# A change to a kernel

A Trainium2 kernel in raw Bass. Each change is traced through the code before it is run; then its result is given, and at the end why.

## The inputs

The reference program's inputs, by name, type and shape:

~~~text
x: float32 [8192, 128]
adj: int32 [8192, 8192]
L1_gnn_W: float32 [128, 128]
L1_gnn_a: float32 [256, 1]
L2_gnn_W: float32 [128, 128]
L2_gnn_a: float32 [256, 1]
L3_gnn_W: float32 [128, 128]
L3_gnn_a: float32 [256]
~~~

## The kernel

This version passes the check below. Parts that the changes do not touch are left out, as marked.

~~~python
from contextlib import ExitStack
import concourse.bass as bass
from concourse import mybir
F32 = mybir.dt.float32
BF16 = mybir.dt.bfloat16
FP8 = mybir.dt.float8e4
I32 = mybir.dt.int32
U32 = mybir.dt.uint32
U8 = mybir.dt.uint8
U16 = mybir.dt.uint16
ALU = mybir.AluOpType
ACT = mybir.ActivationFunctionType
AXX = mybir.AxisListType.X
P = 128
N = 8192
F = 128
T = N // P
WORD = 16
WPG = P // WORD
COLS = 2 * WPG
NW = N // WORD
EXPONENT = 0x7F800000
MORE = 8
DEEP = 4
SLOTS = 24
SIZES = (12, 3, 2, 2, 5)
GROUPS = len(SIZES)
FIRST = [sum(SIZES[:g]) for g in range(GROUPS)]
SURE = 2
HALF = SLOTS // 2
LATER = 2
SRT = (SLOTS + 7) // 8 * 8
CI = 512
NC = N // CI
TC = CI // P
STORE_AT = (0, 1, 3, 5)
STORES = TC * len(STORE_AT)
TRB = 8
PIECES = 4
PW = N // PIECES
HT = PW // P // TRB
COUNT_AT = {2: (0, 1), 3: (2,), 4: (3,), 5: (4,), 6: (5,), 7: (6, 7)}
BIG = 3.0e38
EPS = 1e-5
THR = 1e-4
TINY = 1e-30
QJ = T // 4
SPREAD_AT = 51
THETA_AT = 56
RATIO_AT = 8
CHAIN = 2
LN_EXP = "natural_log_exp_and_others"
STEPS_SET = "sigmoid_and_others"
WR = 8
AR = 4
AHEAD_AT = 1
LAG = 4
STEEP = 2.0 ** 30
EXPO_AT = 50
XW_AT = 36
NORM = 8
BEHIND = 4
GXP = 8
def hold(eng, sem, value):
    eng.wait_ge(sem, value)
    if not isinstance(value, int):
        eng.sem_inc(SPARE[0], 1)
SPARE = []
SEMS = []
class Phase:
    def __init__(self, nc):
        self.nc, self.all = nc, []
    def __enter__(self):
        SEMS[:] = [self.take]
        return self
    def take(self, name):
        self.all.append(self.nc.alloc_semaphore(name=name))
        return self.all[-1]
    def __exit__(self, *_):
        self.nc.all_engine_barrier()
        self.nc.clear_and_free_semaphores(self.all)
        self.nc.all_engine_barrier()
class Steps:
    def __init__(self, eng, sem, base=0):
        self.eng, self.sem, self.base, self.n = eng, sem, base, 0
    def did(self, ins):
        self.n += 1
        ins.then_inc(self.sem, 1)
    def settle(self):
        if self.base + self.n > 0:
            self.eng.wait_ge(self.sem, self.base + self.n)
    def do(self, ins):
        self.did(ins)
        self.settle()
class Tally:
    def __init__(self, eng, sem, start=0):
        self.eng, self.sem, self.n = eng, sem, 0
        self.reg = eng.alloc_register(f"tally_{sem.name}")
        eng.reg_mov(self.reg, start)
    def wait(self, n=1):
        self.eng.reg_add(self.reg, self.reg, n)
        hold(self.eng, self.sem, self.reg)
    def did(self, ins):
        self.n += 1
        ins.then_inc(self.sem, 1)
    def settle(self):
        n, self.n = self.n, 0
        self.wait(n)
    def do(self, ins):
        self.did(ins)
        self.settle()
def neighbour_max(nc, x, adj, mask_t, x_ext, nm, deg, consts):
    ident_b, ident, powers, code_no, firsts, found, due = consts
    with ExitStack() as ctx:
        sb = lambda n, s, d: ctx.enter_context(nc.sbuf_tensor(n, s, d))
# ... lines 116 to 119 left out
        top = sb("top", [P, 2, CI], F32)
# ... lines 121 to 130 left out
        base = sb("base", [P, SRT], I32)
# ... lines 132 to 134 left out
        need = sb("need", [P, 2, 4], BF16)
# ... lines 136 to 140 left out
        tp = [ctx.enter_context(nc.psum_tensor(f"tp{i}", [P, TRB, P], BF16)) for i in range(2)]
        tally = ctx.enter_context(nc.psum_tensor("tally", [P, T, COLS], F32))
        first_ps = ctx.enter_context(nc.psum_tensor("first_ps", [P, 2, CI], F32))
        sums = ctx.enter_context(nc.psum_tensor("sums", [P, 2, CI], F32))
        cnt, code_ps, before = tally[:, :, COLS - 1], tally[:, :, 0:WPG], tally[:, :, WPG:COLS - 1]
# ... lines 146 to 190 left out
        FJ = 32
# ... lines 192 to 215 left out
        def _(pool):
# ... lines 217 to 226 left out
            def gather(k, first, number, done):
                for s in range(first, first + number):
                    pool.indirect_dma_start(ring[:, s, :], None, x_ext,
                                            bass.IndirectOffsetOnAxis(ap=idx[:, k, s:s + 1], axis=0)).then_inc(done, 16)
            def report():
                extra.wait(0)
                blanks.wait(0)
                pool.sem_inc(rest_ready, 1)
            def tile(t, k, paced=True):
                def follow(part):
                    if paced:
                        hold(pool, transposed, t * 8 + LATER * 8 + part)
# ... lines 239 to 266 left out
            pool.wait_ge(missed_ready, 1)
            nc.gpsimd.partition_all_reduce(missed_all[:, :], missed[:, :], P, bass.bass_isa.ReduceOp.max).then_inc(missed_shared, 1)
        @block.scalar
        def _(act):
            act.sem_inc(evacuated, 2)
            def lone_pair(p, b):
                hold(act, first_made, p + 1)
                nc.scalar.activation(lone[:, b, :, :], first_ps[:, :, :], ACT.Relu, saturate=False).then_inc(lone_made, 1)
            def phase(t, q, k, turn=True, needs=True, pairs=None, quad=None):
                for e in range(8):
                    if turn:
# ... lines 278 to 290 left out
            def store(quad, piece):
                if piece == 0:
                    act.wait_ge(evacuated, 2 + (quad + 1) * TC * 8)
                g = T // STORES
                rows = mask_t[quad, :, piece * g * CI:(piece + 1) * g * CI]
                act.dma_start(rows, stage[:, quad % 2, piece * g:(piece + 1) * g, :].rearrange("p a b -> p (a b)").bitcast(U8)).then_inc(stage_out[quad % 2], 16)
# ... lines 297 to 309 left out
        def _(pe):
            pe.wait_ge(split, 5)
            def turn(t, e):
                if e % HT == 0:
                    hold(pe, adj_in[e // HT], (t + 1) * 16)
                pe.wait_ge(evacuated, t * 8 + e + 1)
                for i in range(TRB):
                    j = (e * TRB + i) * P
                    last = nc.tensor.transpose(tp[e % 2][:, i, :], low_half[:, j // PW, j % PW:j % PW + P], ident_b[:, :])
                last.then_inc(transposed, 1)
            def rows_in_need(s, k, turns):
                hold(pe, evacuated, (s + 2) * 8 + 2 if turns else T * 8 + 2)
                hold(pe, need_made, s + 1)
                nc.tensor.matmul(need_ps, ones[:, :], need[:, k % 2, :], start=True, stop=True).then_inc(need_summed, 1)
            def count(q, k, e):
                for g in range(e * TRB, (e + 1) * TRB):
                    last = nc.tensor.matmul(tally[:, g, :], stage[:, q, g, k * P:(k + 1) * P], powers[:, :], start=True, stop=True)
                return last
            def firsts_of(p, q, n):
                hold(pe, lone_made, p)
                for a in range(2):
                    last = nc.tensor.matmul(first_ps[:, a, :], firsts[:, :], stage[:, q, 2 * n + a, :], start=True, stop=True)
                last.then_inc(first_made, 1)
            def sum_pair(p, b, n):
                hold(pe, lone_made, p + 1)
                hold(pe, sums_used, p + 1)
                for a in range(2):
                    for part_ in range(3):
                        last = nc.tensor.matmul(sums[:, a, :], xs[:, part_, 2 * n + a, :], lone[:, b, a, :], start=(part_ == 0), stop=(part_ == 2))
                last.then_inc(sums_ready, 1)
            def turn_top(quad):
                hold(pe, top_merged, quad + 1)
                for k in range(TC):
                    last = nc.tensor.transpose(turned_ps[:, k * P:(k + 1) * P], merged[:, k * P:(k + 1) * P], ident[:, :])
                last.then_inc(top_turned, 1)
            def phase(t, q, k, turns=True, needs=True, quad=None, tops=True):
                for e in range(8):
                    if turns:
# ... lines 348 to 395 left out
        def _(dve):
# ... lines 397 to 412 left out
            def pair(p, n):
                hold(dve, sums_ready, p + 1)
                if n == 0:
                    nc.vector.tensor_copy(top[:, :, :], sums[:, :, :]).then_inc(sums_used, 1)
                else:
                    nc.vector.tensor_tensor(out=top[:, :, :], in0=top[:, :, :], in1=sums[:, :, :], op=ALU.max).then_inc(sums_used, 1)
            def larger(to, first, second, number):
                tree.settle()
                return nc.vector.tensor_tensor(out=ring[:, to:to + number, :], in0=ring[:, first:first + number, :],
                                               in1=ring[:, second:second + number, :], op=ALU.max)
            def into(s, first, second):
                tree.settle()
                one = lambda i: nm[:, bass.ds(s, 1), :] if i is None else ring[:, i:i + 1, :]
                return nc.vector.tensor_tensor(out=nm[:, bass.ds(s, 1), :], in0=one(first), in1=one(second), op=ALU.max)
            def merge(quad):
                hold(dve, sums_used, (quad + 1) * (T // 2) + 1)
                nc.vector.tensor_tensor(out=merged[:, :], in0=top[:, 0, :], in1=top[:, 1, :], op=ALU.max).then_inc(top_merged, 1)
            def take_top(quad):
                hold(dve, top_turned, quad + 1)
                tiles = nm[:, bass.ds(quad * TC, TC), :].rearrange("p k f -> p (k f)")
                nc.vector.tensor_tensor(out=tiles, in0=tiles, in1=turned_ps, op=ALU.max).then_inc(top_used, 1)
            def phase(t, k, extracts=True, finishes=True, quad=None, tops=True):
                s = t - 1
                old = t - 3
                h = HALF
                tops = tops and quad is not None and k == 0
                def bits(ap):
                    return ap.bitcast(I32)
                def step(e):
                    if quad is not None:
                        pair(quad * 32 + 8 * k + e, 8 * k + e)
# ... lines 444 to 565 left out
            steps.do(nc.vector.tensor_tensor(out=due[:, :], in0=due[:, :], in1=lowest[:, :], op=ALU.max))
            nc.vector.tensor_reduce(missed[:, :], due[:, :], axis=AXX, op=ALU.max).then_inc(missed_ready, 1)
            dve.wait_ge(missed_shared, 1)
            nc.vector.tensor_copy(flag[:, :], missed_all[:, :]).then_inc(flag_ready, 1)
# ... lines 570 to 573 left out
            with dve.If(more != 0):
# ... lines 575 to 577 left out
                with dve.Fori(0, T) as t:
# ... lines 579 to 584 left out
                    with dve.Fori(0, chunks) as s:
# ... lines 586 to 590 left out
                        hold(dve, fb_step, n + 1)
                        nc.vector.tensor_reduce(ring[:, 1, :], tmp.rearrange("p (j f) -> p f j", f=F), axis=AXX, op=ALU.max).then_inc(fb_step, 1)
                        hold(dve, fb_step, n + 2)
                        nc.vector.tensor_tensor(out=ring[:, 0, :], in0=ring[:, 0, :], in1=ring[:, 1, :], op=ALU.max).then_inc(fb_step, 1)
                        hold(dve, fb_step, n + 3)
                    nc.vector.tensor_copy(nm[:, bass.ds(t, 1), :].rearrange("p o f -> p (o f)"), ring[:, 0, :]).then_inc(fb_adj_used, 1)
                    hold(dve, fb_adj_used, t + 2)
def first_norm(nc, x, X, deg, has, stats):
    with ExitStack() as ctx:
        sem = SEMS[0]
        bn = ctx.enter_context(nc.sbuf_tensor("bn0", [P, T, 6], F32))
        xin = ctx.enter_context(nc.sbuf_tensor("xin", [P, T, F], F32))
        x_in, step, bn_done, ag_done = sem("x_again"), sem("step0"), sem("bn_done"), sem("ag_done")
        block = ctx.enter_context(nc.Block())
        @block.sync
        def _(sp):
            sp.dma_start(xin[:, :, :], x.rearrange("(t p) f -> p t f", p=P)).then_inc(x_in, 16)
        @block.vector
        def _(dve):
            s = Steps(dve, step)
            s.do(nc.vector.tensor_scalar(has[:, :], deg[:, :], 1.0, None, ALU.min))
            s.do(nc.vector.tensor_tensor(out=X[:, :, :], in0=X[:, :, :], in1=has[:, :].unsqueeze(2).to_broadcast([P, T, F]), op=ALU.mult))
            dve.wait_ge(x_in, 16)
            s.do(nc.vector.tensor_tensor(out=X[:, :, :], in0=X[:, :, :], in1=xin[:, :, :], op=ALU.add))
            for t in range(T):
                nc.vector.bn_stats(bn[:, t, :], X[:, t, :]).then_inc(bn_done, 1)
            dve.wait_ge(bn_done, T)
            for t in range(T):
                nc.vector.bn_aggr(stats[:, t, :], bn[:, t, :]).then_inc(ag_done, 1)
            dve.wait_ge(ag_done, T)
def attention_layer(nc, layer, W, a_src, a_dst, mask_t, X, has, stats, rstd, ident, lastrow, nhd, dest, out=None):
    cut, fresh = layer == 1, layer <= 2
    with ExitStack() as ctx:
        sb = lambda n, s, d: ctx.enter_context(nc.sbuf_tensor(f"{n}_{layer}", s, d))
        names = [0]
        def sem(n):
            names[0] += 1
            return SEMS[0](f"{n}_{layer}")
        XT = sb("XT", [P, N], F32)
        GX = sb("GX", [P, T, F], F32)
        Wn = sb("Wn", [P, F], F32)
        WT = sb("WT", [P, F], F32)
        Wa = None if cut else sb("Wa", [P, F + 1], F32)
        A3 = sb("A3", [P, 3], F32)
        U3 = sb("U3", [P, 3], F32)
        Urep = sb("Urep", [P, P], F32)
        sdh = sb("sdh", [P, T, 3], F32)
        dm = sb("dm", [P, 2], F32)
        D = sb("D", [P, 2], F32)
        nb = sb("nb", [P, 3], F32)
        E = sb("E", [P, T], F32)
        G = sb("G", [P, T], F32)
        zc = sb("zc", [P, 1], F32)
        mrow = sb("mrow", [1, F + 1], F32)
        cm = None if cut else sb("cm", [P, P], F32)
        if cut:
            steep = sb("steep", [P, 1], F32)
            offset = sb("offset", [P, T], F32)
            lift = sb("lift", [P, P], BF16)
            three = sb("three", [P, P], BF16)
            ident16 = sb("ident16", [P, P], BF16)
            zcol = sb("zcol", [P, T], F32)
            qcol = sb("qcol", [P, T], F32)
            qz = sb("qz", [P, T + TC, 2], F32)
            colparts = sb("colparts", [P, T + TC, 3], BF16)
        bn = sb("bn", [P, TC, 6], F32)
        mv = sb("mv", [P, TC, 2], F32)
        rs = sb("rs", [P, TC], F32)
        epsc = sb("epsc", [P, 1], F32)
        banks = [ctx.enter_context(nc.psum_tensor(f"bank{i}_{layer}", [P, 512], F32)) for i in range(8)]
        m = sb("m", [P, 2, T, CI], FP8)
        mask_in = [[sem(f"mask_in{b}{k}") for k in range(4)] for b in range(2)]
        def load_mask(sp, c, b, k):
            src = mask_t[bass.ds(c, 1), :, :].rearrange("c p (t n) -> p (c t) n", n=CI)
            sp.dma_start(m[:, b, k * QJ:(k + 1) * QJ, :].bitcast(U8), src[:, k * QJ:(k + 1) * QJ, :]).then_inc(mask_in[b][k], 16)
        with ExitStack() as pctx:
            psem = lambda n: SEMS[0](f"{n}_{layer}")
            if cut:
                B = pctx.enter_context(nc.sbuf_tensor("B_1", [P, T], F32))
                low = pctx.enter_context(nc.sbuf_tensor("low_1", [P, 1], F32))
                rest = pctx.enter_context(nc.sbuf_tensor("rest_1", [P, T], F32))
            w_in, step, eps_made, rstd_made = psem("w_in"), psem("prep_step"), psem("eps_made"), psem("rstd_made")
            x_ready, tr, ev = psem("x_ready"), psem("tr"), psem("ev")
            wt_ps, wt_sb, u_ps, u_sb = psem("wt_ps"), psem("wt_sb"), psem("u_ps"), psem("u_sb")
            cm_sb, wa_ps = psem("cm_sb"), psem("wa_ps")
            sd_ps, dm_sb, d_all, nb_sb, egb = psem("sd_ps"), psem("dm_sb"), psem("d_all"), psem("nb_sb"), psem("egb")
            mean_sb, mean_ps = psem("mean_sb"), psem("mean_ps")
            block = pctx.enter_context(nc.Block())
            NG = T // 4
            @block.sync
            def _(sp):
                sp.dma_start(Wn[:, :], W).then_inc(w_in, 16)
                sp.dma_start(A3[:, 0:1], a_src).then_inc(w_in, 16)
                sp.dma_start(A3[:, 1:2], a_dst).then_inc(w_in, 16)
                for b in range(2):
                    for k in range(4):
                        load_mask(sp, b, b, k)
            @block.gpsimd
            def _(pool):
                pool.wait_ge(dm_sb, 1)
                nc.gpsimd.partition_all_reduce(D[:, 0:1 + cut], dm[:, 0:1 + cut], P, bass.bass_isa.ReduceOp.max).then_inc(d_all, 1)
            @block.tensor
            def _(pe):
                def weights():
                    pe.wait_ge(w_in, 48)
                    nc.tensor.transpose(banks[4][:, 0:P], Wn[:, :], ident[:, :]).then_inc(wt_ps, 1)
                    pe.wait_ge(wt_sb, 2)
                    nc.tensor.matmul(banks[5][:, 0:3], WT[:, :], A3[:, :], start=True, stop=True).then_inc(u_ps, 1)
                    if not cut:
                        pe.wait_ge(cm_sb, 1)
                        nc.tensor.matmul(banks[7][:, 0:F], cm[:, :], Wn[:, :], start=True, stop=True).then_inc(wa_ps, 1)
                    pe.wait_ge(u_sb, 2)
                def scores(g):
                    pe.wait_ge(ev, g + 1)
                    for t in range(4 * g, 4 * g + 4):
                        last = nc.tensor.matmul(banks[6][:, 3 * t:3 * t + 3], XT[:, t * P:(t + 1) * P], U3[:, :], start=True, stop=True)
                    return last
                for g in range(NG):
# ... lines 709 to 712 left out
                    for k in range(4):
                        last = nc.tensor.transpose(banks[g % 4][:, k * P:(k + 1) * P], X[:, 4 * g + k, :], ident[:, :])
                    last.then_inc(tr, 1)
                    if g == BEHIND - 1:
# ... lines 717 to 722 left out
                if not cut:
                    pe.wait_ge(mean_sb, 1)
                    nc.tensor.matmul(banks[4][0:1, 0:F], zc[:, :], Wn[:, :], start=True, stop=True).then_inc(mean_ps, 1)
            @block.scalar
            def _(act):
# ... lines 728 to 733 left out
                for g in range(NG):
                    act.wait_ge(tr, g + 1)
                    nc.scalar.activation(XT[:, g * CI:(g + 1) * CI], banks[g % 4][:, :], ACT.Copy).then_inc(ev, 1)
                act.wait_ge(nb_sb, 1)
                nc.scalar.activation(E[:, :], sdh[:, :, 1], ACT.Exp, bias=nb[:, 0:1], scale=0.8).then_inc(egb, 1)
                nc.scalar.activation(G[:, :], sdh[:, :, 1], ACT.Exp, bias=nb[:, 1:2], scale=0.2).then_inc(egb, 1)
                if cut:
                    nc.scalar.activation(B[:, :], sdh[:, :, 1], ACT.Exp, bias=nb[:, 2:3]).then_inc(egb, 1)
                    nc.scalar.activation(qcol[:, :], zcol[:, :], ACT.Exp, scale=-0.8).then_inc(egb, 1)
            @block.vector
            def _(dve):
# ... lines 745 to 748 left out
                nc.vector.memset(epsc[:, :], EPS).then_inc(eps_made, 1)
                nc.vector.memset(A3[:, 2:3], 1.0).then_inc(wt_sb, 1)
                if fresh:
                    dve.wait_ge(rstd_made, 2)
                    for g in range(T // NORM):
                        at = slice(g * NORM, (g + 1) * NORM)
                        wide = lambda ap: ap.unsqueeze(2).to_broadcast([P, NORM, F])
                        s.do(nc.vector.tensor_tensor(out=X[:, at, :], in0=X[:, at, :], in1=wide(stats[:, at, 0]), op=ALU.subtract))
                        nc.vector.tensor_tensor(out=X[:, at, :], in0=X[:, at, :], in1=wide(rstd[:, at]), op=ALU.mult).then_inc(x_ready, 1)
                dve.wait_ge(wt_ps, 1)
                nc.vector.tensor_copy(WT[:, :], banks[4][:, 0:P]).then_inc(wt_sb, 1)
                dve.wait_ge(u_ps, 1)
                nc.vector.tensor_copy(U3[:, :], banks[5][:, 0:3]).then_inc(u_sb, 1)
                dve.wait_ge(u_sb, 1)
                nc.vector.tensor_copy(Urep[:, :], U3[:, 0:1].to_broadcast([P, P])).then_inc(u_sb, 1)
                if not cut:
                    dve.wait_ge(wa_ps, 1)
# ... lines 766 to 774 left out
                if cut:
# ... lines 776 to 778 left out
                    s.do(nc.vector.tensor_tensor(out=dm[:, 1:2], in0=dm[:, 1:2], in1=low[:, :], op=ALU.max))
                nc.vector.tensor_reduce(dm[:, 0:1], sdh[:, :, 1], axis=AXX, op=ALU.max).then_inc(dm_sb, 1)
                dve.wait_ge(d_all, 1)
                for k, r in enumerate((-0.8, -0.2, -1.0)):
                    s.did(nc.vector.tensor_scalar(nb[:, k:k + 1], D[:, 0:1], r, None, ALU.mult))
                if cut:
                    s.did(nc.vector.tensor_scalar(zcol[:, :], sdh[:, :, 0], D[:, 0:1], 0.0, ALU.add, ALU.max))
                s.settle()
                dve.sem_inc(nb_sb, 1)
                dve.wait_ge(egb, 4 if cut else 2)
                if cut:
                    s.do(nc.vector.tensor_scalar(steep[:, :], D[:, 1:2], 2.5 / STEEP, TINY, ALU.mult, ALU.add))
                    s.do(nc.vector.reciprocal(steep[:, :], steep[:, :]))
                    s.do(nc.vector.tensor_scalar(offset[:, :], sdh[:, :, 1], steep[:, 0:1], -STEEP, ALU.mult, ALU.add))
                    s.did(nc.vector.tensor_scalar(lift[:, :], ident[:, :], STEEP, None, ALU.mult))
                    s.did(nc.vector.tensor_copy(ident16[:, :], ident[:, :]))
# ... lines 795 to 798 left out
                    s.did(nc.vector.tensor_scalar(qz[:, 0:T, 0], qcol[:, :], THR, None, ALU.mult))
                    s.did(nc.vector.tensor_scalar(qz[:, 0:T, 1], zcol[:, :], -4.0, None, ALU.mult))
                    s.do(nc.vector.tensor_scalar(rest[:, :], sdh[:, :, 0], steep[:, 0:1], None, ALU.mult))
                    for k in range(3):
                        s.do(nc.vector.tensor_copy(colparts[:, 0:T, k], rest[:, :]))
                        if k < 2:
                            s.do(nc.vector.tensor_tensor(out=rest[:, :], in0=rest[:, :], in1=colparts[:, 0:T, k], op=ALU.subtract))
                    s.settle()
                    v = sdh[:, :, 2]
                    s.do(nc.vector.tensor_scalar(v, v, 0.0, None, ALU.not_equal))
                    s.did(nc.vector.tensor_tensor(out=G[:, :], in0=G[:, :], in1=v, op=ALU.mult))
                    s.did(nc.vector.tensor_tensor(out=B[:, :], in0=B[:, :], in1=v, op=ALU.mult))
                    s.settle()
                if cut:
                    s.do(nc.vector.memset(dest["tiny"][:, :], TINY))
                    s.do(nc.vector.memset(dest["kg"][:, :, :], 0.0))
                    s.do(nc.vector.memset(dest["km"][:, :, :], 0.0))
                    for src, at, out in ((B, 0, "km"), (G, 3, "km")):
                        s.do(nc.vector.tensor_copy(rest[:, :], src[:, :]))
                        for k in range(3):
                            part = dest[out][:, :, at + k]
                            s.do(nc.vector.tensor_copy(part, rest[:, :]))
                            s.do(nc.vector.tensor_tensor(out=rest[:, :], in0=rest[:, :], in1=part, op=ALU.subtract))
                    s.do(nc.vector.tensor_copy(dest["kg"][:, :, 0:3], dest["km"][:, :, 0:3]))
                    s.do(nc.vector.tensor_scalar(dest["kg"][:, :, 3:6], dest["km"][:, :, 3:6], -1.0, None, ALU.mult))
                    s.do(nc.vector.memset(dest["km"][:, :, 0:3], 0.0))
                    s.do(nc.vector.tensor_copy(dest["km"][:, :, 6], v))
                else:
                    dve.wait_ge(mean_ps, 1)
                    s.did(nc.vector.tensor_copy(mrow[0:1, 0:F], banks[4][0:1, 0:F]))
                    s.did(nc.vector.memset(mrow[0:1, F:F + 1], 1.0))
                s.settle()
        w = sb("w", [P, WR, CI], F32)
        qb = sb("q", [P, 2, CI], F32)
        num = sb("num", [P, CI], F32)
        hp = sb("hp", [P, TC, F], F32)
        ex = num[:, :].rearrange("p (k f) -> p k f", f=F) if cut else sb("ex", [P, TC, F], F32)[:, :, :]
        rd = sb("rd", [P, TC], F32)
        z = None if cut else sb("z", [P, 2, CI], F32)
        nhc = None if cut else sb("nhc", [1, 2, CI], F32)
        z_ps, z_made, nh_in = sem("z_ps"), sem("z_made"), [sem("nh_in0"), sem("nh_in1")]
        if cut:
            above = sb("above", [P, AR, CI], FP8)
            u = sb("u", [P, 4, CI], FP8)
            den7 = sb("den7", [P, CI], F32)
            parts = sb("parts", [P, CI], BF16)
            now = sb("now", [P, TC, 3], BF16)
            xt = sb("xt", [P, CI], F32)
            den3 = sb("den3", [P, TC, 3], F32)
            den = sb("den", [P, TC], F32)
            logs = sb("logs", [P, TC], F32)
            over = sb("over", [P, TC], F32)
            rowq = sb("rowq", [P, TC, 2], F32)
            bsum = sb("bsum", [P, TC], F32)
            part8 = sb("part8", [P, TC], F32)
            rowq_made, bsum_made, over_made = sem("rowq_made"), sem("bsum_made"), sem("over_made")
            limit = sb("limit", [P, TC], F32)
            safe = sb("safe", [P, TC], F32)
            tiny = dest["tiny"]
            ratio = sb("ratio", [P, 2, TC], F32)
            theta = sb("theta", [P, 2, CI], F32)
        x_normed, out_written, gx_made, mv_made, rs_made = sem("x_normed"), sem("out_written"), sem("gx_made"), sem("mv_made"), sem("rs_made")
        q_ready, q_used, w_made, w_used = sem("q_ready"), sem("q_used"), sem("w_made"), sem("w_used")
        num_ready, num_used, acc_done = sem("num_ready"), sem("num_used"), sem("acc_done")
        post_ps, post_step, post_used, ex_done, mn_done = sem("post_ps"), sem("post_step"), sem("post_used"), sem("ex_done"), sem("mn_done")
        if cut:
            den_clear, parts_turned, parts_made, lifted, den_made, g_made, g_used, u_made, den_sb, den_turned, den_taken, chain, ln_done, limit_made, theta_turned, th_done, ratio_made, xt_made, xw_made, now_made = (
                sem(n) for n in ("den_clear", "parts_turned", "parts_made", "lifted", "den_made", "g_made", "g_used", "u_made", "den_sb", "den_turned", "den_taken", "chain", "ln_done", "limit_made", "theta_turned", "th_done", "ratio_made", "xt_made", "xw_made", "now_made"))
        block = ctx.enter_context(nc.Block())
        acc = banks[0:2]
        hb = banks[2:4]
        lift_ps = (banks[3], banks[7])
        xw = banks[6]
        den_ps = banks[6][:, 0:3 * TC]
        parts_ps = banks[6][0:3, 0:CI // 2].bitcast(BF16)
        theta_ps = banks[5]
        row_bank = banks[5] if cut else banks[7]
        PO = CI // 2
        made = [0]
        def chunks(eng, chunk, end, say_last=False):
            chunk(0, 0, True)
            with eng.Fori(0, NC // 2 - 1) as it:
                chunk(it * 2 + 1, 1, False)
                chunk(it * 2 + 2, 0, False)
            if say_last:
                chunk(NC - 1, 1, False, True)
            else:
                chunk(NC - 1, 1, False)
            end(NC - 1, 1)
        @block.sync
        def _(sp):
            def store(c):
                hold(sp, x_normed, (c + 1) * TC)
                col = bass.ds(c * TC, TC)
                sp.dma_start(out.rearrange("(t p) f -> p t f", p=P)[:, col, :], X[:, col, :]).then_inc(out_written, 16)
# ... lines 894 to 904 left out
        if cut:
            @block.gpsimd
            def _(pool):
                chain_steps = Tally(pool, chain)
                def next_parts(c):
                    nc.gpsimd.tensor_copy(now[:, :, :], colparts[:, bass.ds(c * TC, TC), :]).then_inc(now_made, 1)
                def next_rowq(c):
                    nc.gpsimd.tensor_copy(rowq[:, :, :], qz[:, bass.ds(c * TC, TC), :]).then_inc(rowq_made, 1)
                next_rowq(0)
                next_parts(0)
                def chunk(c, b):
                    s = chain_steps
                    col = bass.ds(c * TC, TC)
                    hold(pool, den_taken, c + 1)
                    s.do(nc.gpsimd.tensor_tensor(out=den[:, :], in0=den3[:, :, 1], in1=qcol[:, col], op=ALU.mult))
                    s.do(nc.gpsimd.tensor_tensor(out=den[:, :], in0=den[:, :], in1=den3[:, :, 0], op=ALU.add))
                    hold(pool, parts_made, c + 1)
                    next_parts(c + 1)
                    hold(pool, limit_made, (c + 1) * TC)
                    next_rowq(c + 1)
                    hold(pool, post_used, c + 1)
                    nc.gpsimd.tensor_copy(xt[:, :], XT[:, bass.ds(c * CI, CI)]).then_inc(xt_made, 1)
                with pool.Fori(0, NC // 2) as it:
                    chunk(it * 2, 0)
                    chunk(it * 2 + 1, 1)
        else:
            @block.gpsimd
            def _(pool):
                def load(c, b):
                    pool.dma_start(nhc[0:1, b, :], nhd[:, bass.ds(c * CI, CI)]).then_inc(nh_in[b], 16)
                for b in range(2):
                    load(b, b)
                with pool.Fori(0, NC // 2 - 1) as it:
                    for b in range(2):
                        hold(pool, post_ps, it * 2 + b + 1)
                        load(it * 2 + b + 2, b)
        @block.tensor
        def _(pe):
            def row_terms(c):
                if cut and (not isinstance(c, int) or c > 0):
                    hold(pe, th_done, c)
                nc.tensor.matmul(row_bank[:, :], Urep[:, :], XT[:, bass.ds(c * CI, CI)], start=True, stop=True).then_inc(z_ps, 1)
            def turn_parts(c):
                if not isinstance(c, int) or c > 0:
                    hold(pe, den_taken, c)
                hold(pe, now_made, c + 1)
                for k in range(TC):
                    last = nc.tensor.transpose(parts_ps[:, k * P:(k + 1) * P], now[:, k, :], ident16[:, :])
                last.then_inc(parts_turned, 1)
            def post(c, b):
                if not cut:
                    pe.wait_ge(nh_in[b], (c - b + 2) * 8)
                pe.wait_ge(num_ready, c + 1)
                pe.wait_ge(post_used, c + 1)
                if cut:
                    hold(pe, xt_made, c + 1)
                for k in range(TC):
                    out = hb[k // 2]
                    o = (k % 2) * PO
                    lhs = num[:, k * P:(k + 1) * P]
                    if cut:
                        nc.tensor.matmul(hb[0][:, k * F:(k + 1) * F], lhs, Wn[:, :], start=True, stop=True)
                        last = nc.tensor.matmul(xw[:, k * F:(k + 1) * F], xt[:, k * P:(k + 1) * P], Wn[:, :], start=True, stop=True)
                    else:
                        nc.tensor.matmul(out[:, o:o + F + 1], lhs, Wa[:, :], start=True, stop=False)
                        last = nc.tensor.matmul(out[:, o:o + F + 1], nhc[0:1, b, k * P:(k + 1) * P], mrow[0:1, :], start=False, stop=True)
                last.then_inc(post_ps, 1)
            def lifted_scores(c, b, j):
                if j == 0:
                    hold(pe, parts_made, c + 1)
                if j % QJ == 0:
                    hold(pe, mask_in[b][j // QJ], (c - b + 2) * 8)
                hold(pe, g_made, c * T + j + 1)
                out = lift_ps[j % 2]
                nc.tensor.matmul(out[:, :], three[:, :], parts[:, :], start=True, stop=False)
                nc.tensor.matmul(out[:, :], lift[:, :], m[:, b, j, :], start=False, stop=True).then_inc(lifted, 1)
            def denominators(c, b, j):
                for d in range(2):
                    g_in_order.wait()
                for d in range(2):
                    at = 64 * d
                    nc.tensor.matmul(banks[4][at:at + 8, :], dest["kg"][:, j + d, :], above[:, (j + d) % AR, :],
                                     start=(j == 0), stop=(j == T - 2), skip_group_check=True)
                    last = nc.tensor.matmul(banks[4][at + 32:at + 40, :], dest["km"][:, j + d, :], m[:, b, j + d, :],
                                            start=(j == 0), stop=(j == T - 2), skip_group_check=True)
                last.then_inc(g_used, 2)
            def ahead_of(c, b, state, scores):
                while state[0] < scores or (scores == T and state[1] < T):
                    if state[0] < T:
                        lifted_scores(c, b, state[0])
                        state[0] += 1
                    if state[0] - state[1] >= LAG or state[0] == T:
                        denominators(c, b, state[1])
                        state[1] += 2
            def turn_sums(c):
                hold(pe, den_sb, c + 1)
                if not isinstance(c, int) or c > 0:
                    hold(pe, post_used, c)
                for k in range(TC):
                    last = nc.tensor.matmul(den_ps[:, 3 * k:3 * k + 3], den7[:, k * P:(k + 1) * P], dest["sel"][:, :, 0], start=True, stop=True)
                last.then_inc(den_turned, 1)
            def turn_limits(c):
                hold(pe, limit_made, (c + 1) * TC)
                hold(pe, z_made, c + 1)
                for k in range(TC):
                    last = nc.tensor.transpose(theta_ps[:, k * P:(k + 1) * P], limit[:, k:k + 1].to_broadcast([P, P]), ident[:, :])
                last.then_inc(theta_turned, 1)
            def chunk(c, b, first, last_chunk=False):
                if first:
                    row_terms(0)
                    if cut:
                        turn_parts(0)
                        ahead_of(0, 0, [0, 0], T)
                        turn_sums(0)
                        turn_limits(0)
                if cut and not last_chunk:
                    turn_parts(c + 1)
                    row_terms(c + 1)
                state = [0, 0]
                for j in range(T):
                    if j == (24 if cut else 8) and not first:
                        if cut:
                            hold(pe, den_taken, c + 1)
# ... lines 1028 to 1032 left out
                    if cut and not last_chunk:
                        ahead_of(c + 1, 1 - b, state, min(T, max(0, (j - AHEAD_AT) * 2 // 3 * 2)))
                        if j == SPREAD_AT:
                            turn_sums(c + 1)
                        if j == THETA_AT:
                            turn_limits(c + 1)
                    if first and j % GXP == 0:
                        pe.wait_ge(gx_made, (j // GXP + 1) * (1 if cut else 2))
                    w_in_order.wait()
                    last = nc.tensor.matmul(acc[b][:, :], GX[:, j, :], w[:, j % WR, :], start=(j == 0), stop=(j == T - 1))
                    last.then_inc(w_used, 1)
            w_in_order = Tally(pe, w_made)
            g_in_order = Tally(pe, g_made, 2) if cut else None
            if cut:
                pe.sem_inc(g_made, 2)
            chunks(pe, chunk, post, True)
        @block.scalar
        def _(act):
            def take(c, b):
                hold(act, w_used, WR + (c + 1) * T)
                hold(act, num_used, c + 1)
                nc.scalar.activation(num[:, :], acc[b][:, :], ACT.Copy).then_inc(num_ready, 1)
            def expo(c):
                hold(act, mn_done, c + 1)
                nc.scalar.activation(ex, ex, ACT.Exp).then_inc(ex_done, 1)
            def spread(c):
                hold(act, mv_made, (c + 1) * TC)
                nc.scalar.activation(rs[:, :], mv[:, :, 1], ACT.Ln, bias=epsc[:, 0:1]).then_inc(rs_made, 1)
                hold(act, rs_made, c * 2 + 1)
                nc.scalar.activation(rs[:, :], rs[:, :], ACT.Exp, scale=-0.5).then_inc(rs_made, 1)
            def chunk(c, b, first):
                hold(act, q_used, c + 1)
                hold(act, z_ps, c + 1)
                nc.scalar.activation(z[:, b, :], banks[7][:, :], ACT.Relu, bias=D[:, 0:1]).then_inc(z_made, 1)
                hold(act, z_made, c + 1)
                nc.scalar.activation(qb[:, b, :], z[:, b, :], ACT.Exp, scale=-0.8).then_inc(q_ready, 1)
                if not first:
                    take(c - 1, 1 - b)
                    expo(c - 1)
                    spread(c - 1)
            def row_values(c, b):
                hold(act, parts_turned, c + 1)
                nc.scalar.activation(parts[0:3, :], parts_ps[:, :], ACT.Copy).then_inc(parts_made, 1)
                hold(act, q_used, c + 1)
                hold(act, z_ps, c + 1)
                nc.scalar.activation(qb[:, b, :], row_bank[:, :], ACT.Relu, bias=D[:, 0:1]).then_inc(z_made, 1)
                hold(act, z_made, c + 1)
                nc.scalar.activation(qb[:, b, :], qb[:, b, :], ACT.Exp, scale=-0.8).then_inc(q_ready, 1)
            def take_xw(c):
                hold(act, post_ps, c + 1)
                nc.scalar.activation(hp[:, :, :].rearrange("p k f -> p (k f)"), xw[:, :], ACT.Copy).then_inc(xw_made, 1)
            def limits(c, b, expo_of=None):
                nc.scalar.preload_act_table_set(STEPS_SET)
                for j in range(T):
                    if j == XW_AT and expo_of is not None:
                        take_xw(expo_of)
                    if j == EXPO_AT and expo_of is not None:
                        expo(expo_of)
                    above_free.wait()
                    hold(act, lifted, c * T + j + 1)
                    nc.scalar.activation(above[:, j % AR, :], lift_ps[j % 2][:, :], ACT.Sigmoid, bias=offset[:, j:j + 1], saturate=False).then_inc(g_made, 1)
                hold(act, g_used, AR + (c + 1) * T)
                nc.scalar.activation(den7[:, :], banks[4][:, :], ACT.Copy).then_inc(den_sb, 1)
                nc.scalar.preload_act_table_set(LN_EXP)
                hold(act, den_turned, c + 1)
                hold(act, ratio_made, c + 1)
                nc.scalar.activation(den3[:, :, :].rearrange("p k n -> p (k n)"), den_ps, ACT.Copy).then_inc(den_taken, 1)
                hold(act, den_taken, c + 1)
                hold(act, rowq_made, c + 1)
                nc.scalar.activation(bsum[:, :], den3[:, :, 0], ACT.Copy, scale=THR, bias=TINY).then_inc(bsum_made, 1)
                hold(act, bsum_made, c + 1)
                for k in range(TC):
                    nc.scalar.activation(logs[:, k:k + 1], den3[:, k, 1:2], ACT.Ln, bias=bsum[:, k:k + 1], scale=rowq[:, k, 0:1]).then_inc(ln_done, 1)
                hold(act, ln_done, (c + 1) * TC)
                for k in range(TC):
                    nc.scalar.activation(over[:, k:k + 1], logs[:, k:k + 1], ACT.Relu, bias=rowq[:, k, 1:2], scale=-4.0).then_inc(over_made, 1)
                nc.scalar.activation(part8[:, :], logs[:, :], ACT.Copy, scale=0.8).then_inc(over_made, 1)
                hold(act, over_made, (c + 1) * (TC + 1))
                for k in range(TC):
                    nc.scalar.activation(limit[:, k:k + 1], over[:, k:k + 1], ACT.Exp, bias=part8[:, k:k + 1], scale=-0.8).then_inc(limit_made, 1)
                hold(act, theta_turned, c + 1)
                nc.scalar.activation(theta[:, b, :], theta_ps[:, :], ACT.Copy).then_inc(th_done, 1)
            def cut_chunk(c, b, first):
                if first:
                    row_values(0, 0)
                    limits(0, 0)
                row_values(c + 1, 1 - b)
                if not first:
                    take(c - 1, 1 - b)
                limits(c + 1, 1 - b, None if first else c - 1)
            def end(c, b):
                take(c, b)
                expo(c)
                if not cut:
                    spread(c)
            if cut:
                act.sem_inc(g_used, AR)
                above_free = Tally(act, g_used)
                act.wait_ge(den_clear, 2)
                cut_chunk(0, 0, True)
                with act.Fori(0, NC // 2 - 1) as it:
                    cut_chunk(it * 2 + 1, 1, False)
# ... lines 1135 to 1140 left out
                expo(NC - 1)
            else:
                nc.scalar.preload_act_table_set(LN_EXP)
                chunks(act, chunk, end)
        @block.vector
        def _(dve):
            dve.sem_inc(post_used, 1)
            dve.sem_inc(num_used, 1)
            dve.sem_inc(w_used, WR)
            if cut:
# ... lines 1151 to 1154 left out
            if cut:
                u_done = Tally(dve, u_made)
                nc.vector.memset(banks[4][:, :], 0.0).then_inc(den_clear, 1)
                nc.vector.memset(parts[:, :], 0.0).then_inc(den_clear, 1)
            def ratio_step(c, b, k):
                if k == 0:
                    hold(dve, chain, c * CHAIN + 2)
                    post_steps.do(nc.vector.tensor_scalar(safe[:, :], den[:, :], TINY, None, ALU.max))
                elif k == 1:
                    post_steps.do(nc.vector.reciprocal(safe[:, :], safe[:, :]))
                else:
                    nc.vector.tensor_tensor(out=ratio[:, b, :], in0=den3[:, :, 2], in1=safe[:, :], op=ALU.mult).then_inc(ratio_made, 1)
# ... lines 1167 to 1207 left out
            def standardise(c):
                hold(dve, rs_made, c * 2 + 2)
                hold(dve, mv_made, (c + 1) * TC)
                for k in range(TC):
                    xk = X[:, bass.ds(c * TC + k, 1), :].rearrange("p o f -> p (o f)")
                    nc.vector.tensor_scalar(xk, xk, mv[:, k, 0:1], rs[:, k:k + 1], ALU.subtract, ALU.mult).then_inc(x_normed, 1)
            def weigh(i):
                at = slice(i * GXP, (i + 1) * GXP)
                wide = F if cut else F - 1
                nc.vector.tensor_tensor(out=GX[:, at, 0:wide], in0=X[:, at, 0:wide], in1=G[:, at].unsqueeze(2).to_broadcast([P, GXP, wide]), op=ALU.mult).then_inc(gx_made, 1)
                if not cut:
                    nc.vector.tensor_copy(GX[:, at, F - 1], G[:, at]).then_inc(gx_made, 1)
            def chunk(c, b, first, last_chunk=False):
                q = qb[:, b, :]
# ... lines 1222 to 1225 left out
                if cut:
                    hold(dve, th_done, c + 1)
                    def keep(j):
                        if j % QJ == 0:
                            hold(dve, mask_in[b][j // QJ], wait_of(c, b))
                        nc.vector.scalar_tensor_tensor(out=u[:, j % 4, :], in0=theta[:, b, :], scalar=E[:, j:j + 1], in1=m[:, b, j, :],
                                                       op0=ALU.is_le, op1=ALU.mult, saturate=False).then_inc(u_made, 1)
                    keep(0)
                    for j in range(T):
                        if RATIO_AT <= j < RATIO_AT + 3:
                            ratio_step(c, b, j - RATIO_AT)
                        if j + 1 < T:
                            keep(j + 1)
                        u_done.wait()
                        w_free.wait()
                        nc.vector.scalar_tensor_tensor(out=w[:, j % WR, :], in0=q, scalar=E[:, j:j + 1], in1=u[:, j % 4, :],
                                                       op0=ALU.max, op1=ALU.mult).then_inc(w_made, 1)
                        if j == 36 and not first:
                            post(c - 1, 1 - b)
                        if j == 48 and not first:
                            post_rest(c - 1, 1 - b)
                else:
                    for j in range(T):
                        if j % QJ == 0:
                            hold(dve, mask_in[b][j // QJ], wait_of(c, b))
                        if first and j % GXP == 2 and j + GXP < T + 2:
                            weigh(j // GXP + 1)
                        w_free.wait()
                        nc.vector.scalar_tensor_tensor(out=w[:, j % WR, :], in0=q, scalar=E[:, j:j + 1], in1=m[:, b, j, :],
                                                       op0=ALU.max, op1=ALU.mult).then_inc(w_made, 1)
                        if j == 24 and not first:
                            post(c - 1, 1 - b)
# ... lines 1258 to 1263 left out
            def wait_of(c, b):
                return (c - b + 2) * 8
            def end(c, b):
                post(c, b)
                post_rest(c, b)
                if not cut:
                    standardise(c)
            chunks(dve, chunk, end, True)
def program(nc, x, adj, W1, a1, W2, a2, W3, a3, out):
    mask_t = nc.dram_tensor("mask_t", [NC, P, T * CI], U8, kind="Internal").ap()
    x_ext = nc.dram_tensor("x_ext", [N + 1, F], F32, kind="Internal").ap()
    nhd = nc.dram_tensor("nhd", [1, N], F32, kind="Internal").ap()
    with ExitStack() as ctx:
        SPARE[:] = [ctx.enter_context(nc.semaphore("spare"))]
        sb = lambda n, s, d: ctx.enter_context(nc.sbuf_tensor(n, s, d))
        X = sb("X", [P, T, F], F32)
# ... lines 1280 to 1286 left out
        with Phase(nc), ExitStack() as c0:
            sb0 = lambda n, s, d: c0.enter_context(nc.sbuf_tensor(n, s, d))
# ... lines 1289 to 1292 left out
            with ExitStack() as c1:
                power_i = c1.enter_context(nc.sbuf_tensor("power_i", [P, WPG], I32))
                earlier = c1.enter_context(nc.sbuf_tensor("earlier", [P, WPG - 1], F32))
                firsts_f = c1.enter_context(nc.sbuf_tensor("firsts_f", [P, WPG, WORD], F32))
# ... lines 1297 to 1327 left out
                def _(dve):
                    dve.wait_ge(made, 5)
                    nc.vector.tensor_copy(ident_b[:, :], ident[:, :]).then_inc(used, 1)
                    nc.vector.tensor_scalar(power_i[:, :], power_i[:, :], 23, None, ALU.logical_shift_left).then_inc(used, 1)
                    dve.wait_ge(made, 7)
                    nc.vector.tensor_copy(powers[:, 0:WPG], power_i[:, :].bitcast(F32)).then_inc(again, 1)
                    nc.vector.memset(powers[:, COLS - 1:COLS], 1.0).then_inc(again, 1)
                    dve.wait_ge(made, 10)
                    nc.vector.tensor_copy(powers[:, WPG:COLS - 1], earlier[:, :]).then_inc(again, 1)
                    dve.wait_ge(made, 15)
                    nc.vector.tensor_copy(firsts[:, :], firsts_f[:, :, :].rearrange("p w b -> p (w b)")).then_inc(again, 1)
                    dve.wait_ge(again, 4)
            neighbour_max(nc, x, adj, mask_t, x_ext, X, deg, (ident_b, ident, powers, code_no, firsts, has, rstd))
            first_norm(nc, x, X, deg, has, stats)
        with Phase(nc), ExitStack() as c2:
            nohas = c2.enter_context(nc.sbuf_tensor("nohas", [P, T], F32))
            nhT = c2.enter_context(nc.sbuf_tensor("nhT", [T, P], F32))
            tps = c2.enter_context(nc.psum_tensor("tps", [T, P], F32))
# ... lines 1346 to 1348 left out
            def _(dve):
                nc.vector.tensor_scalar(nohas[:, :], has[:, :], -1.0, 1.0, ALU.mult, ALU.add).then_inc(a, 1)
                dve.wait_ge(b, 1)
                nc.vector.tensor_copy(nhT[:, :], tps[:, :]).then_inc(c, 1)
            @block.tensor
            def _(pe):
                pe.wait_ge(a, 1)
                nc.tensor.transpose(tps[:, :], nohas[:, :], ident[:, :]).then_inc(b, 1)
            @block.sync
            def _(sp):
                sp.wait_ge(c, 1)
                sp.dma_start(nhd.rearrange("o (t p) -> (o t) p", p=P), nhT[:, :]).then_inc(d, 16)
                sp.wait_ge(d, 16)
        kg = sb("kg", [P, T, 8], BF16)
        km = sb("km", [P, T, 8], BF16)
        tiny = sb("tiny", [P, 1], F32)
        dest = {"kg": kg, "km": km, "sel": sel, "tiny": tiny}
# ... lines 1366 to 1371 left out
_INS = ["x", "adj", "L1_gnn_W", "L1_gnn_a", "L2_gnn_W", "L2_gnn_a", "L3_gnn_W", "L3_gnn_a"]
def kernel(**inputs):
# ... lines 1374 to 1378 left out
    for name in _INS:
# ... lines 1380 to 1383 left out
        args.append(nc.dram_tensor(f"in_{name}", a.shape, mybir.dt.from_np(a.dtype), kind="ExternalInput").ap())
    out = nc.dram_tensor("out", (N, F), F32, kind="ExternalOutput").ap()
# ... lines 1386 to 1389 left out
~~~

## The check

Each version is built for the chip and then run in the instruction-level simulator with its race detector on. The run must end, and the outputs must be finite and agree with the reference within bounds. A version can fail by a data race, a semaphore race, a deadlock, NaN or inf, wrong values, a read of memory that it has not written, or a refusal by the build. The simulator fills memory that was never written with NaN and refuses most reads of bytes that still belong to an earlier tile. The race detector takes semaphore waits and drains, with what follows from them, as order. Queue order serves between TensorE's matmuls and transposes, except in the row-tile case below; on another engine it does not order a compute instruction's write after an earlier compute instruction's read, whatever the distance. It also counts as data races, when nothing orders them, two engines on one PSUM bank and 32-partition quadrant, reads included; two matmuls from different row tiles of one tiling mode into one bank and quadrant; and two Pool instructions in which different Q7 cores both read or both write the same 16 partitions, the cores being counted from each operand's start partition. A wait on an engine's compute instruction covers its earlier compute instructions. Most reads of SBUF or PSUM bytes last written under another tensor's name are refused, padding included.

## Change 1, to the kernel above

~~~diff
--- before.py
+++ after.py
@@ -52,9 +52,10 @@
 LN_EXP = "natural_log_exp_and_others"
 STEPS_SET = "sigmoid_and_others"
 WR = 8
-AR = 4
+BATCH = 8
+AR = BATCH + 2
 AHEAD_AT = 1
-LAG = 4
+LAG = BATCH + 2
 STEEP = 2.0 ** 30
 EXPO_AT = 50
 XW_AT = 36
@@ -629,12 +630,8 @@
         XT = sb("XT", [P, N], F32)
         GX = sb("GX", [P, T, F], F32)
         Wn = sb("Wn", [P, F], F32)
-        WT = sb("WT", [P, F], F32)
         Wa = None if cut else sb("Wa", [P, F + 1], F32)
-        A3 = sb("A3", [P, 3], F32)
-        U3 = sb("U3", [P, 3], F32)
         Urep = sb("Urep", [P, P], F32)
-        sdh = sb("sdh", [P, T, 3], F32)
         dm = sb("dm", [P, 2], F32)
         D = sb("D", [P, 2], F32)
         nb = sb("nb", [P, 3], F32)
@@ -649,7 +646,6 @@
             lift = sb("lift", [P, P], BF16)
             three = sb("three", [P, P], BF16)
             ident16 = sb("ident16", [P, P], BF16)
-            zcol = sb("zcol", [P, T], F32)
             qcol = sb("qcol", [P, T], F32)
             qz = sb("qz", [P, T + TC, 2], F32)
             colparts = sb("colparts", [P, T + TC, 3], BF16)
@@ -665,7 +661,10 @@
             sp.dma_start(m[:, b, k * QJ:(k + 1) * QJ, :].bitcast(U8), src[:, k * QJ:(k + 1) * QJ, :]).then_inc(mask_in[b][k], 16)
         with ExitStack() as pctx:
             psem = lambda n: SEMS[0](f"{n}_{layer}")
+            psb = lambda n, s: pctx.enter_context(nc.sbuf_tensor(f"{n}_{layer}", s, F32))
+            WT, A3, U3, sdh = psb("WT", [P, F]), psb("A3", [P, 3]), psb("U3", [P, 3]), psb("sdh", [P, T, 3])
             if cut:
+                zcol = psb("zcol", [P, T])
                 B = pctx.enter_context(nc.sbuf_tensor("B_1", [P, T], F32))
                 low = pctx.enter_context(nc.sbuf_tensor("low_1", [P, 1], F32))
                 rest = pctx.enter_context(nc.sbuf_tensor("rest_1", [P, T], F32))
@@ -840,7 +839,7 @@
         if cut:
             above = sb("above", [P, AR, CI], FP8)
             u = sb("u", [P, 4, CI], FP8)
-            den7 = sb("den7", [P, CI], F32)
+            den7 = num
             parts = sb("parts", [P, CI], BF16)
             now = sb("now", [P, TC, 3], BF16)
             xt = sb("xt", [P, CI], F32)
@@ -979,15 +978,14 @@
                 nc.tensor.matmul(out[:, :], three[:, :], parts[:, :], start=True, stop=False)
                 nc.tensor.matmul(out[:, :], lift[:, :], m[:, b, j, :], start=False, stop=True).then_inc(lifted, 1)
             def denominators(c, b, j):
-                for d in range(2):
-                    g_in_order.wait()
-                for d in range(2):
-                    at = 64 * d
-                    nc.tensor.matmul(banks[4][at:at + 8, :], dest["kg"][:, j + d, :], above[:, (j + d) % AR, :],
-                                     start=(j == 0), stop=(j == T - 2), skip_group_check=True)
-                    last = nc.tensor.matmul(banks[4][at + 32:at + 40, :], dest["km"][:, j + d, :], m[:, b, j + d, :],
-                                            start=(j == 0), stop=(j == T - 2), skip_group_check=True)
-                last.then_inc(g_used, 2)
+                g_in_order.wait(BATCH)
+                for i in range(j, j + BATCH):
+                    at = 64 * (i % 2)
+                    nc.tensor.matmul(banks[4][at:at + 8, :], dest["kg"][:, i, :], above[:, i % AR, :],
+                                     start=(i < 2), stop=(i >= T - 2), skip_group_check=True)
+                    last = nc.tensor.matmul(banks[4][at + 32:at + 40, :], dest["km"][:, i, :], m[:, b, i, :],
+                                            start=(i < 2), stop=(i >= T - 2), skip_group_check=True)
+                last.then_inc(g_used, BATCH)
             def ahead_of(c, b, state, scores):
                 while state[0] < scores or (scores == T and state[1] < T):
                     if state[0] < T:
@@ -995,7 +993,7 @@
                         state[0] += 1
                     if state[0] - state[1] >= LAG or state[0] == T:
                         denominators(c, b, state[1])
-                        state[1] += 2
+                        state[1] += BATCH
             def turn_sums(c):
                 hold(pe, den_sb, c + 1)
                 if not isinstance(c, int) or c > 0:
@@ -1092,6 +1090,7 @@
                     hold(act, lifted, c * T + j + 1)
                     nc.scalar.activation(above[:, j % AR, :], lift_ps[j % 2][:, :], ACT.Sigmoid, bias=offset[:, j:j + 1], saturate=False).then_inc(g_made, 1)
                 hold(act, g_used, AR + (c + 1) * T)
+                hold(act, num_used, max(c, 1) if isinstance(c, int) else c)
                 nc.scalar.activation(den7[:, :], banks[4][:, :], ACT.Copy).then_inc(den_sb, 1)
                 nc.scalar.preload_act_table_set(LN_EXP)
                 hold(act, den_turned, c + 1)
~~~

### Trace

1. Hunks in order.
   - Constants: `BATCH = 8`, `AR` 4 to 10, `LAG` 4 to 10. They touch `above`, `g_made`, `g_used`.
   - `WT`, `A3`, `U3`, `sdh` leave the layer's context, and so does `zcol`.
   - They reappear through `psb` in `pctx`, ahead of `B`, `low`, `rest`.
   - `den7 = num` replaces a 2048-byte buffer.
   - `denominators` handles 8 tiles into banks[4] with one wait and one `g_used` increment.
   - `state[1] += BATCH`.
   - `limits` gains a hold on `num_used` before it writes `den7`.

2. Space. Per partition, `above` grows from 4*512 to 10*512 bytes, +3072. Gone from the main part are `den7` 2048, `WT` 512, `sdh` 768, `zcol` 256, `A3` and `U3` 24, or 3608 in all. Net is -536 before padding. The preparation part holds the same tensors in another order. Layers 2 and 3 only lose bytes in the main part. Space gives no failure.

3. Are the moved tensors read after `pctx` closes? `WT` feeds banks[5] in `weights()`, `A3` the same matmul, `U3` feeds `scores` and `Urep`, and `sdh` feeds `E`, `G`, `B`, `offset`, `qz`, `rest`: all in the preparation block. `zcol` is read by `qcol[:, :], zcol[:, :], ACT.Exp` and by `qz[:, 0:T, 1]`. Printed main code reads `qz`, `qcol`, `colparts`, `offset`, `E`, `G`, all kept outside. DMAs into `A3` are covered by `pe.wait_ge(w_in, 48)`; the outstanding mask DMAs write `m`, which did not move. `w` may land on the freed bytes, but each `w` slot is written before PE reads it. No stale name is visible.

4. Tally counts in `denominators`. `g_in_order` starts at 2 and PE increments `g_made` by 2. The first `wait(8)` holds at 10, so 8 activations (0 to 7) are complete. The eighth batch of chunk 0 holds at 66, meaning 64 made. Chunk 1's first holds at 74. One wait for 8 equals the former eight single waits taken together.

5. Batch schedule in `ahead_of`. Scores 0 to 9 give state (10, 0); difference 10 runs batch 0..7, state (10, 8). Next come (18, 8) to (18, 16), and so on to (58, 48) to (58, 56). At state[0] = 64 the second clause runs 56..63, ending (64, 64). Eight batches of 8 cover T = 64, none running past index 63. A scores limit between batches leaves state intact.

6. Can PE and ACT block each other? `lifted_scores(9)` holds `g_made` at 10, so items 0..7 are made. ACT item n waits `g_used >= n + 1` with 10 initial, so n - 9 items must be consumed. Items 0..9 need none; item 10 needs 1 and is supplied by batch 0, issued before score 10. Middle: score 17 needs items to 15; item 15 needs 6 consumed and has 8. Item 18 needs 9, given by batch 8..15, issued right after score 17. End: score 63 needs items to 61; item 61 needs 52 consumed and has 56. The final batch needs item 63, which needs 54. No cycle.

7. Slots: `j % 10` restarts at 0 each chunk although 64 % 10 = 4. Does item 0 of the next chunk overwrite slot 0 while item 60 is being read? The tally alone would permit it, asking only 55 consumed. However, `hold(act, g_used, AR + (c + 1) * T)` at the end of the previous `limits` requires all 64. Within a chunk, slot i % 10 is rewritten by i + 10, whose wait requires item i consumed. Closed by that hold and `above_free.wait()`.

8. Accumulation: even i goes to partitions 0 and 32, odd i to 64 and 96. `start=(i < 2)` fires once per quadrant (i = 0, 1), and stop fires at 62, 63. The Trainium skill's PSUM page says groups in different quadrants of one bank are independent, so no start clears another's bits. All four outputs use K = 128, so no separate row tiles arise. Values match the old order.

9. Bank 4 reuse: the next chunk's start matmul follows `turn_sums`, where PE holds `den_sb`. The later `den7` copy still precedes it. The initial memset covers all partitions, so unwritten rows read zero.

10. `num` as `den7`. ACT writes it in `limits(c')` and PE reads it in `turn_sums(c')`. Before that, in the same `cut_chunk`, `take(c'-2)` wrote `num`, PE `post(c'-2)` read it, and DVE and ACT used it as `ex`. `take(c)` treats `num_used >= c + 1` as chunk c-1 finished, so c'-2 finished is `num_used >= c'`. c' = 0 and 1 use 1, the initial increment, and no take has occurred. For the first loop trip c' = 2, the value is 2. The count fits. `num_used`'s increment is inside the partly omitted `post` or `post_rest`, so its exact instruction cannot be checked.

11. The other direction: `take(c'-1)` overwrites `den7` after PE reads it. ACT has held `den_turned` at c' + 1 inside `limits`, ordering read before write. `ex` is written again only after that take and PE's `post`. The copy writes the full [128, 512] under the name `num` before PE reads it.

12. New hold as deadlock source. ACT reaches it in chunk c's window after item 63. DVE calls `post_rest(c - 1)` at j = 48, needing `ex_done`, sent by `expo` at ACT index 50. Scores 0..49 are in by PE j = 39, and item 50's copy of `num` needs DVE's `post` at 36, whose ring space needs about 29 weights used. PE blocks on `den_sb` only at j = 51, having waited for w 50, which DVE issues after `post_rest` at 48. So the increment precedes the blockage if it is in `post` or `post_rest`. Scores reach 64 at PE j = 49, so ACT can finish its items. No cycle is visible.

13. ACT index 36 waits `post_ps` from PE j = 24; PE by then has asked for at most 28 scores, needing items to 25. The larger batches ask for no item that the preceding score did not already require. The mask reload conditions on SP are left out; denominators for a chunk still end before `turn_sums`, hence before `th_done` lets DVE use that mask.

14. Weighing: no certain fault was found. The riskiest access is ACT's `den7` copy over `num`, closed by `hold(act, num_used, max(c, 1) if isinstance(c, int) else c)` before it and `hold(act, den_turned, c + 1)` after. Residual risk is the omitted `num_used` increment and omitted SP waits. The forecast is a pass.

Verdict before the run: it passes the check (chance of passing: 85 in 100).

### Result

The version passed the check. It also gave the right result on a Trainium2 chip.

## Why change 1 passed

A near version was refused by the build:

~~~text
AssertionError: ran out of SBUF while allocating tensor xt_1 (dt.float32[128, 512]); need 2048B, have 360B (base=228984, top=229344)
  line 1386, in kernel: program(nc, *args, out)
  line 1367, in program: attention_layer(nc, 1, W1, a1[0:F, :], a1[F:2 * F, :], mask_t, X, has, stats, rstd, ident, lastrow, nhd, dest)
  line 847, in attention_layer: xt = sb("xt", [P, CI], F32)
  line 625, in <lambda>: sb = lambda n, s, d: ctx.enter_context(nc.sbuf_tensor(f"{n}_{layer}", s, d))
~~~

From that version to this one:

~~~diff
--- before.py
+++ after.py
@@ -54,5 +54,5 @@
 WR = 8
 BATCH = 8
-AR = 2 * BATCH
+AR = BATCH + 2
 AHEAD_AT = 1
 LAG = BATCH + 2
@@ -631,10 +631,6 @@
         GX = sb("GX", [P, T, F], F32)
         Wn = sb("Wn", [P, F], F32)
-        WT = sb("WT", [P, F], F32)
         Wa = None if cut else sb("Wa", [P, F + 1], F32)
-        A3 = sb("A3", [P, 3], F32)
-        U3 = sb("U3", [P, 3], F32)
         Urep = sb("Urep", [P, P], F32)
-        sdh = sb("sdh", [P, T, 3], F32)
         dm = sb("dm", [P, 2], F32)
         D = sb("D", [P, 2], F32)
@@ -651,5 +647,4 @@
             three = sb("three", [P, P], BF16)
             ident16 = sb("ident16", [P, P], BF16)
-            zcol = sb("zcol", [P, T], F32)
             qcol = sb("qcol", [P, T], F32)
             qz = sb("qz", [P, T + TC, 2], F32)
@@ -667,5 +662,8 @@
         with ExitStack() as pctx:
             psem = lambda n: SEMS[0](f"{n}_{layer}")
+            psb = lambda n, s: pctx.enter_context(nc.sbuf_tensor(f"{n}_{layer}", s, F32))
+            WT, A3, U3, sdh = psb("WT", [P, F]), psb("A3", [P, 3]), psb("U3", [P, 3]), psb("sdh", [P, T, 3])
             if cut:
+                zcol = psb("zcol", [P, T])
                 B = pctx.enter_context(nc.sbuf_tensor("B_1", [P, T], F32))
                 low = pctx.enter_context(nc.sbuf_tensor("low_1", [P, 1], F32))
@@ -842,5 +840,5 @@
             above = sb("above", [P, AR, CI], FP8)
             u = sb("u", [P, 4, CI], FP8)
-            den7 = sb("den7", [P, CI], F32)
+            den7 = num
             parts = sb("parts", [P, CI], BF16)
             now = sb("now", [P, TC, 3], BF16)
@@ -1093,4 +1091,5 @@
                     nc.scalar.activation(above[:, j % AR, :], lift_ps[j % 2][:, :], ACT.Sigmoid, bias=offset[:, j:j + 1], saturate=False).then_inc(g_made, 1)
                 hold(act, g_used, AR + (c + 1) * T)
+                hold(act, num_used, max(c, 1) if isinstance(c, int) else c)
                 nc.scalar.activation(den7[:, :], banks[4][:, :], ACT.Copy).then_inc(den_sb, 1)
                 nc.scalar.preload_act_table_set(LN_EXP)
~~~

The place most easily broken is SBUF space in layer 1. The near version's message says `xt_1` needs 2048 bytes and has 360, so it is 1688 short. The tensors printed after `xt` (`den3` to `theta`) add 4320 bytes unpadded, of which `theta` is 4096, making 6008 in all.

Three edits cover this. `AR = BATCH + 2` shrinks `above` from 8192 to 5120 bytes, saving 3072. `den7 = num` saves 2048. Moving `WT`, `A3`, `U3`, `sdh` and `zcol` into `pctx` frees 1560 for the main part. Together that is 6680, about 672 to spare. By this count each of the three is needed. The limit comes from the message, the sizes from the code.

Two of these need protection. Ten slots suffice because score `j` waits for item `j - 2`, and PE issues each batch of 8 once scores lead by `LAG` (10), or all 64 scores are in, before it waits for an item that needs the freed slots. Sharing `num` is kept safe by `hold(act, num_used, max(c, 1) if isinstance(c, int) else c)` before ACT's copy and `hold(act, den_turned, c + 1)` before the later `take`. Removing the `num_used` hold is not run.

The trace in hindsight. Step 2 decided the space question: its net of -536 bytes against the passing kernel is right, though it gave no absolute total. Steps 5 to 7 settle the ten-slot ring, and steps 10 and 11 the reuse of `num`.

One detail in step 12 is false: "item 50's copy of `num`" is `nc.scalar.activation(ex, ex, ACT.Exp)`, an in-place exponential that waits on `mn_done`. The ordering argued there is unaffected. Step 13 says that the larger batches ask for no item that the preceding score did not require. That is false for the final batch: score 63 needs items to 61, while the batch 56..63 also needs 62 and 63. Step 6 had already covered that batch: item 63 needs 54 consumed and has 56, so its conclusion stands.

Steps 10 and 12 rested on the omitted `num_used` increment, and step 13 on omitted SP waits. The pass shows no checker fault from either in this version, and the chip run gave the right result; neither shows the exact lines.

To carry over. When a deeper ring is paid for by aliasing one buffer and moving set-up tensors to a shorter scope, add up the bytes at the fullest point, including tensors allocated after the first one that could fail. Then find the wait on each side of the shared buffer's two uses.
